# A change to a kernel

A Trainium2 kernel in raw Bass. Each change is traced through the code before it is run; then its result is given, and at the end why.

## The inputs

From the reference program:

~~~python
kernel_name = 'mk_adj_preln_d2_adj_r2_4e5a16'
_drawn_inputs = setup_inputs
def setup_inputs(seed: int=0):
    np.random.seed(seed)
    _w = jnp.asarray
    def _rec_inputs():
        import jax
        import jax.numpy as jnp
        _gk = jax.random.key(seed)
        x = -0.000929 + 1 * jax.random.normal(jax.random.fold_in(_gk, 1), (8192, 128), jnp.float32)
        _w = (1.0 + jnp.arange(8192, dtype=jnp.float32)) ** (-0.5)
        _w = _w / _w.mean()
        _pij = jnp.clip(0.000488281 * _w[:, None] * _w[None, :], 0.0, 1.0)
        _a = jax.random.uniform(jax.random.fold_in(_gk, 2), (8192, 8192)) < _pij
        _a = jnp.logical_or(_a, jnp.eye(8192, dtype=bool))
        _af = _a.astype(jnp.float32)
        _af = _af * jax.random.uniform(jax.random.fold_in(_gk, 3), (8192, 8192), jnp.float32, 0.05, 1)
        adj = _af
        return (x, adj)
    x, adj = _rec_inputs()
    def _L0_gnn_setup():
        import jax, jax.numpy as jnp
        import numpy as np
        CUTOFF = 0.5
        key = jax.random.key(seed)
        k_z, k_d, k_w, k_mu, k_sg = jax.random.split(key, 5)
        N, D_IN, D_OUT = (4096, 128, 128)
        z = jax.random.normal(k_z, (N, D_IN), dtype=jnp.float32)
        dist_matrix = jax.random.uniform(k_d, (N, N), dtype=jnp.float32)
        W = jax.random.normal(k_w, (D_IN, D_OUT), dtype=jnp.float32)
        B = jnp.zeros((D_OUT,), dtype=jnp.float32)
        mu = jax.random.normal(k_mu, (1,), dtype=jnp.float32)
        sigma = jax.random.normal(k_sg, (1,), dtype=jnp.float32)
        return {'z': z, 'dist_matrix': dist_matrix, 'W': W, 'B': B, 'mu': mu, 'sigma': sigma}
    _L0_gnn_all = _L0_gnn_setup()
    _L0_gnn_in = {k: v for k, v in _L0_gnn_all.items() if k in ('W', 'B', 'mu', 'sigma')}
    del _L0_gnn_all
    def _L1_gnn_setup():
        import jax, jax.numpy as jnp
        import numpy as np
        N = 4096
        C_IN = 128
        C_OUT = 128
        key = jax.random.key(seed)
        k1, k2, k3, k4 = jax.random.split(key, 4)
        x = jax.random.normal(k1, (N, C_IN), dtype=jnp.float32)
        adj = jax.random.uniform(k2, (N, N), dtype=jnp.float32)
        mask = jax.random.uniform(k3, (N, N), dtype=jnp.float32)
        W = jax.random.normal(k4, (C_OUT, C_IN), dtype=jnp.float32) * (1.0 / np.sqrt(C_IN))
        return {'x': x, 'adj': adj, 'mask': mask, 'W': W}
    _L1_gnn_all = _L1_gnn_setup()
    _L1_gnn_in = {k: v for k, v in _L1_gnn_all.items() if k in ('W',)}
    del _L1_gnn_all
    return {'x': x, 'adj': adj, 'L0_gnn_W': _L0_gnn_in['W'], 'L0_gnn_B': _L0_gnn_in['B'], 'L0_gnn_mu': _L0_gnn_in['mu'], 'L0_gnn_sigma': _L0_gnn_in['sigma'], 'L1_gnn_W': _L1_gnn_in['W']}
def setup_inputs(seed=0):
    import zlib
    import numpy as np
    out = dict(_drawn_inputs(seed))
    spreads = {'L0_gnn_B': (0.0, 0.8)}
    factors = {'L0_gnn_W': 7.581}
    for name, (base, spread) in spreads.items():
        noise = np.random.default_rng([zlib.crc32(name.encode()), seed]).standard_normal(out[name].shape)
        drawn = base * np.exp(spread * noise) if base else spread * noise
        out[name] = jnp.asarray(drawn.astype(out[name].dtype))
    for name, factor in factors.items():
        out[name] = (out[name] * factor).astype(out[name].dtype)
    return out
~~~

## The kernel

This version passes the check below.

~~~python
from contextlib import ExitStack
import concourse.bass as bass
from concourse import mybir
ALU = mybir.AluOpType
ACT = mybir.ActivationFunctionType
F32 = mybir.dt.float32
F32R = mybir.dt.float32r
P = 128
D = 128
N = 8192
CHUNK = 512
NC = N // CHUNK
G = CHUNK // P
TILE = G * CHUNK
A_RING = 8
S_RING = 7
XA_RING = 4
LN_EPS = 1e-5
CUTOFF = 0.5
TINY = 2.0 ** -60
QUOTA = [0, 10] + [12] * 13
S_STEPS = NC * NC
H2_STEP = 6
END_ROWS = [12, 13, 0, 1, 2, 3, 4, 5, 6, 7, 8, 9, 10, 11, 14, 15]
KEPT = [(12, 12), (12, 13), (13, 13)]
OPEN = 4
LAST = S_STEPS - NC
DENSE_RING = 3
DENSE_SLOT = LAST % S_RING
SPLIT_STEP = {10: 3, 11: 3, 13: 5, 12: 7, 14: 12, 15: 16}
SPLIT_AT = {i: [J for J in SPLIT_STEP if SPLIT_STEP[J] == i] for i in SPLIT_STEP.values()}
SPLIT_ORDER = list(SPLIT_STEP)
EVAC = 3
EVAC_STEPS = 3
WIDE_STEP = 6
EVAC_WIDE = 6
AHEAD = 2
STEAL = 0.5
class Chain:
    def __init__(self, row, sources, final):
        self.row, self.sources, self.final = row, sources, final
class Item:
    def __init__(self, row, source, chain, step):
        self.row, self.source, self.chain, self.step = row, source, chain, step
        self.own = chain is None
def slots_of(c):
    if c == 1:
        n = QUOTA[1]
        first = H2_STEP - 1
        return [first + k * (NC - first) // n for k in range(n)]
    if c < NC - 1:
        n = QUOTA[c]
        return [(2 * k + 1) * NC // (2 * n) for k in range(n)]
    n = NC * NC - 2 * NC + 1 - sum(QUOTA) - len(KEPT)
    return [(2 * k + 1) * NC // (2 * n) for k in range(n)]
def next_chain(c, places, done):
    found = None
    late = c == 1 or places[0] >= H2_STEP
    limit = c if late and c < NC - 1 else c - 1
    for row in range(NC):
        if row == c or row == c - 1 and not late:
            continue
        left = [J for J in range(limit) if (row, J) not in done]
        if not left:
            continue
        key = -(STEAL * (row > c) + 1 / len(left)), -row if row < c else row
        if found is None or key > found[0]:
            found = key, row, left
    return found
def make_plan():
    done, chains, items, order = set(KEPT), [], [], [list(range(NC))]
    for c in range(1, NC):
        places = slots_of(c)
        own = [J for J in range(c) if (c, J) not in done][-len(places):]
        steps = sorted({i for i in places if i < NC})
        own_at = {steps[(2 * k + 1) * len(steps) // (2 * len(own))]: J for k, J in enumerate(own)}
        own_at.pop(max(own_at))
        own_at[NC - 1 if NC - 1 in steps else steps[-1]] = own[-1]
        if c == NC - 1:
            own_at = {J: J for J in own}
        done.update((c, J) for J in own)
        free, picked, taken = [], [], set()
        for i in places:
            if i in own_at and i not in taken:
                taken.add(i)
                picked.append((i, c, own_at[i], None))
            else:
                free.append(i)
        while free:
            _, row, left = next_chain(c, free, done)
            left = left[:len(free)]
            chain = Chain(row, left, False)
            chains.append(chain)
            done.update((row, J) for J in left)
            picked += [(i, row, J, chain) for i, J in zip(free, left)]
            free = free[len(left):]
        rest = iter(J for J in range(NC) if J not in own)
        order.append([own_at[i] if i in own_at else next(rest) for i in range(NC)])
        picked.sort(key=lambda p: p[0])
        if c == NC - 1:
            for i in steps:
                here = [n for n, p in enumerate(picked) if p[0] == i]
                own_here = [n for n in here if picked[n][3] is None]
                if own_here:
                    picked.insert(here[len(here) // 2], picked.pop(own_here[0]))
        items += [Item(row, J, chain, c * NC + i) for i, row, J, chain in picked]
    done -= set(KEPT)
    ends = [Chain(row, [J for J in range(NC) if (row, J) not in done], True) for row in END_ROWS]
    chains += ends
    tail = [(ch, J) for ch in ends[:OPEN] for J in ch.sources[:-1]] + [(ch, ch.sources[-1]) for ch in ends[:OPEN]]
    tail += [(ch, J) for ch in ends[OPEN:] for J in ch.sources]
    items += [Item(ch.row, J, ch, S_STEPS + k) for k, (ch, J) in enumerate(tail)]
    for k, ch in enumerate(chains):
        ch.index = k
        begin = min(it.step for it in items if it.chain is ch)
        ch.wide = begin >= LAST + WIDE_STEP
        ch.bank = (k - len(chains) + NC) % OPEN if ch.wide else k % 2
    return chains, items, order
CHAINS, ITEMS, ORDER = make_plan()
STEPS = ITEMS[-1].step + 1
AT_STEP = [[] for _ in range(STEPS + 8)]
for m, it in enumerate(ITEMS):
    it.m = m
    AT_STEP[it.step].append(it)
LOADS = []
S_LOAD = [None] * S_STEPS
for s in range(STEPS):
    if s < S_STEPS:
        S_LOAD[s] = len(LOADS)
        LOADS.append((s, None))
    for it in AT_STEP[s]:
        if it.own:
            it.load = S_LOAD[s]
            LOADS[it.load] = (s, it)
        else:
            it.load = len(LOADS)
            LOADS.append((None, it))
SPLITS = [it for it in ITEMS if it.step >= LAST + SPLIT_STEP.get(it.source, STEPS) and it.row != it.source
          and it.m % 7 not in (1, 4)]
for it in ITEMS:
    it.split = None
for r, it in enumerate(SPLITS):
    it.split = r
Q_COUNT = {"dve": 0, "act": 0}
for it in ITEMS:
    if it.step >= S_STEPS - NC:
        it.by = "act"
    else:
        it.by = "act" if it.m % (5 if it.step < 4 * NC else 4) == 3 and it.row != it.source else "dve"
    it.late = it.row == it.source and it.step >= S_STEPS - NC
    if it.row == it.source:
        it.by = "dve"
    Q_COUNT[it.by] += 1
    it.squares = Q_COUNT[it.by]
def slot_of(t):
    return t % S_RING if t < LAST else DENSE_SLOT + (t - LAST) % DENSE_RING
for it in ITEMS:
    peers = [x for x in ITEMS if x.chain is it.chain and x.row == it.row]
    it.first, it.last = it is peers[0], it is peers[-1]
LATE = [it.m for it in ITEMS if it.late]
OWN_LAST = {it.row: it.m for it in ITEMS if it.own and it.last}
for ch in CHAINS:
    mine = [it for it in ITEMS if it.chain is ch]
    ch.begin, ch.end, ch.first_m, ch.last_m = mine[0].step, mine[-1].step, mine[0].m, mine[-1].m
    ch.before = [x for x in CHAINS[:ch.index] if x.row == ch.row]
EVENTS = sorted([(ch.end + 2 + (S_STEPS if ch.final else 0), 1, ch.row, ch) for ch in CHAINS]
                + [(NC * (c + 1) + 5, 0, c, None) for c in range(NC)], key=lambda e: e[:3])
BEFORE, LATEST = {}, {}
for _, _, row, ch in EVENTS:
    BEFORE[(row, ch)] = LATEST.get(row)
    LATEST[row] = (row, ch)
def first_item(step):
    return [it.m for it in ITEMS if it.step >= step][0]
EVAC_AFTER, EVAC_AT, TRANSFERS = {}, {}, []
for ch in CHAINS:
    if ch.end + EVAC_STEPS < LAST:
        ch.evac = first_item(ch.end + EVAC_STEPS) - 0.5
        EVAC_AT.setdefault(ch.end + EVAC_STEPS, []).append(ch)
    else:
        ch.evac = max(ch.last_m + (EVAC_WIDE if ch.wide else EVAC), CHAINS[ch.index - 1].evac)
        if ch.wide:
            ch.evac = min([ch.evac] + [o.first_m - AHEAD for o in CHAINS[ch.index + 1:] if o.bank == ch.bank])
        EVAC_AFTER.setdefault(min(ch.evac, len(ITEMS)), []).append(ch)
    TRANSFERS.append((ch.evac + 0.2, 0, ch.index))
    ch.after = [o for o in CHAINS[:ch.index] if o.bank == ch.bank]
for c in range(NC):
    TRANSFERS.append((first_item(NC * (c + 1) + 5) + 0.1, 2, c))
TRANSFERS.sort()
def gnn_program(nc, xT, adjT, W0, B0, mu, sigma, W1T, outT):
    with ExitStack() as ctx:
        def sb(name, shape):
            return ctx.enter_context(nc.sbuf_tensor(name, shape, F32))
        def bank(name):
            return ctx.enter_context(nc.psum_tensor(name, [P, CHUNK], F32))
        def sem(name):
            return ctx.enter_context(nc.semaphore(name))
        h1 = sb("h1", [P, NC * G, D])
        h2 = sb("h2", [P, NC * G, D])
        rings = sb("rings", [P, (A_RING + S_RING) * TILE])
        a_ring, s_ring = 0, A_RING
        rings_at = nc.sbuf_base - 4 * (A_RING + S_RING) * TILE
        h1_at = rings_at - 8 * NC * G * D
        def over(name, shape, place):
            return nc.alloc_sbuf_tensor_at(name, shape, F32R, offset=place)
        def slot_at(ring, slot):
            return rings_at + 4 * (ring + slot) * TILE
        low_ring = [over(f"low{n}", [P, TILE], slot_at(a_ring, n)) for n in range(A_RING)]
        high_ring = [over(f"high{n}", [P, TILE], slot_at(s_ring, (DENSE_SLOT + DENSE_RING + n) % S_RING))
                     for n in range(3)]
        h_parts_at = slot_at(s_ring, (DENSE_SLOT + DENSE_RING + 3) % S_RING)
        h2_high, h2_low = {}, {}
        for n, J in enumerate(SPLIT_ORDER):
            place = h_parts_at + 8 * n * G * D if n < 2 else h1_at + 8 * (n - 2) * G * D
            h2_high[J] = over(f"h2_high{J}", [P, G, D], place)
            h2_low[J] = over(f"h2_low{J}", [P, G, D], place + 4 * G * D)
        x_buf = [sb(f"x_buf{n}", [D, CHUNK]) for n in range(2)]
        xa_buf = [sb(f"xa_buf{n}", [D, CHUNK]) for n in range(XA_RING)]
        node_buf = x_buf + xa_buf[2:]
        square_buf = [sb("square_buf", [D, CHUNK]), xa_buf[0]]
        normed_buf = [sb("normed_buf", [D, CHUNK]), xa_buf[1]]
        y_buf = sb("y_buf", [D, CHUNK])
        rstd_columns = sb("rstd_columns", [P, NC * G])
        bias_rows = sb("bias_rows", [P, D])
        w0 = sb("w0", [D, D])
        w1 = sb("w1", [D, D])
        centre_w = sb("centre_w", [D, D])
        mean_of = sb("mean_of", [D, D])
        eye = sb("eye", [P, P])
        small = sb("small", [P, 16])
        mu_c, sigma_c, inv_mu, neg_2c, var2, inv_var2, neg_k, c_sq, exp_bias, tiny_c, eps_c = (
            small[:, n:n + 1] for n in range(11))
        p_l1 = [bank("p_l1a"), bank("p_l1b")]
        p_own = [bank("p_own0"), bank("p_own1")]
        p_x = [bank("p_x0"), bank("p_x1")]
        p_stat = bank("p_stat")
        p_proj = bank("p_proj")
        p_chain = p_x + [p_own[0], p_l1[0]]
        p_node_stat = [p_stat, p_x[0], p_x[1], p_own[1]]
        p_node_proj = [p_proj, p_own[0]]
        a_loaded = [sem(f"a_loaded{n}") for n in range(A_RING)]
        node_loaded = [sem(f"node_loaded{n}") for n in range(4)]
        x_loaded = [sem("x_loaded0"), sem("x_loaded1")]
        weights_loaded = sem("weights_loaded")
        params_loaded = sem("params_loaded")
        param_step = sem("param_step")
        eye_zeroed = sem("eye_zeroed")
        eye_ready = sem("eye_ready")
        diag_marked = sem("diag_marked")
        premasked = sem("premasked")
        ln_done = sem("ln_done")
        recip_done = sem("recip_done")
        squared = sem("squared")
        sens_done = sem("sens_done")
        s_used = sem("s_used")
        q_plain = sem("q_plain")
        q_by = {"dve": sem("q_by_dve"), "act": sem("q_by_act")}
        late_squared = sem("late_squared")
        q_used = sem("q_used")
        high_ready = sem("high_ready")
        low_ready = sem("low_ready")
        h_high_done = sem("h_high_done")
        h_split = sem("h_split")
        node_centred = sem("node_centred")
        node_squared = sem("node_squared")
        node_var = sem("node_var")
        node_log = sem("node_log")
        node_rstd = sem("node_rstd")
        node_relu = sem("node_relu")
        node_projected = sem("node_projected")
        h1_ready = sem("h1_ready")
        x1_added = sem("x1_added")
        row_centred = sem("row_centred")
        row_squared = sem("row_squared")
        row_var = sem("row_var")
        row_log = sem("row_log")
        row_rstd = sem("row_rstd")
        row_relu = sem("row_relu")
        row_projected = sem("row_projected")
        h2_ready = sem("h2_ready")
        y_ready = sem("y_ready")
        y_stored = sem("y_stored")
        xa_added = sem("xa_added")
        end_loaded = sem("end_loaded")
        end_added = sem("end_added")
        end_stored = sem("end_stored")
        xa_stored = [sem(f"xa_stored{n}") for n in range(XA_RING)]
        def tile(ring, slot):
            return rings[:, (ring + slot) * TILE:(ring + slot + 1) * TILE]
        def block_of(ring, slot, g):
            start = (ring + slot) * TILE + g * CHUNK
            return rings[:, start:start + CHUNK]
        def diagonal(ring, slot):
            start = (ring + slot) * TILE
            v = rings[:, start:start + G * (CHUNK + P)]
            return v.rearrange("p (g n) -> p g n", g=G)[:, :, 0:P]
        HALVES = (slice(0, CHUNK // 2), slice(CHUNK // 2, CHUNK))
        def columns(dram, c):
            return dram[:, c * CHUNK:(c + 1) * CHUNK]
        def a_rounds(load):
            return 16 * (load // A_RING + 1)
        block = ctx.enter_context(nc.Block())
        @block.sync
        def _(sp):
            def load_tile(n):
                if n >= A_RING:
                    s, it = LOADS[n - A_RING]
                    if it is not None:
                        sp.wait_ge(q_used, it.m + 1)
                    else:
                        sp.wait_ge(premasked, s + 1)
                s, it = LOADS[n]
                row, J = (s // NC, ORDER[s // NC][s % NC]) if s is not None else (it.row, it.source)
                sp.dma_start(tile(a_ring, n % A_RING), adjT[row * NC + J, :, :]).then_inc(
                    a_loaded[n % A_RING], 16)
            def load_nodes(n):
                if n >= 4:
                    sp.wait_ge(node_centred, n - 3)
                sp.dma_start(node_buf[n % 4][:, :], columns(xT, n)).then_inc(node_loaded[n % 4], 16)
            def load_residual(c):
                if c < 2:
                    sp.wait_ge(node_centred, NC)
                else:
                    sp.wait_ge(row_centred, c - 1)
                if c == 2:
                    sp.wait_ge(y_stored, 16)
                if c > 2:
                    sp.wait_ge(y_ready, c - 2)
                sp.dma_start(x_buf[c % 2][:, :], columns(xT, c)).then_inc(x_loaded[c % 2], 16)
            load_tile(0)
            load_nodes(0)
            load_nodes(1)
            load_tile(1)
            sp.dma_start(mu_c, mu.partition_broadcast(P)).then_inc(params_loaded, 16)
            sp.dma_start(sigma_c, sigma.partition_broadcast(P)).then_inc(params_loaded, 16)
            load_nodes(2)
            sp.dma_start(w0[:, :], W0).then_inc(weights_loaded, 16)
            sp.dma_start(w1[:, :], W1T).then_inc(weights_loaded, 16)
            sp.dma_start(bias_rows[:, :], B0.partition_broadcast(P)).then_inc(weights_loaded, 16)
            n = 2
            for s in range(STEPS):
                c, i = divmod(s, NC)
                if s == NC + 1:
                    load_residual(0)
                if i == 9 and 1 <= c < NC:
                    load_residual(c)
                if s < S_STEPS and S_LOAD[s] >= n:
                    load_tile(S_LOAD[s])
                    n = S_LOAD[s] + 1
                for it in AT_STEP[s]:
                    if it.load >= n:
                        load_tile(it.load)
                        n = it.load + 1
                if s + 1 < NC and s >= 2:
                    load_nodes(s + 1)
            last = CHAINS[-1]
            before = BEFORE[(last.row, last)][1]
            sp.wait_ge(y_stored, 16 * NC)
            if before is not None:
                sp.wait_ge(xa_stored[before.index % XA_RING], 16 * (before.index // XA_RING + 1))
            sp.dma_start(y_buf[:, :], columns(outT, last.row)).then_inc(end_loaded, 16)
            sp.wait_ge(end_added, 1)
            sp.dma_start(columns(outT, last.row)[:, HALVES[0]], y_buf[:, HALVES[0]]).then_inc(end_stored, 16)
        @block.tensor
        def _(pe):
            def l1(t):
                c, i = divmod(t, NC)
                J = ORDER[c][i]
                if c == 0:
                    pe.wait_ge(h1_ready, J + 1)
                if i == 0 and c >= 2:
                    pe.wait_ge(x1_added, c - 1)
                pe.wait_ge(sens_done, t + 1)
                for g in range(G):
                    last = pe.matmul(p_l1[c % 2][:, :], h1[:, J * G + g, :], block_of(s_ring, slot_of(t), g),
                                     start=(i == 0 and g == 0), stop=(i == NC - 1 and g == G - 1))
                last.then_inc(s_used, 1)
            def l2_split(it):
                out = p_own[it.row % 2] if it.own else p_chain[it.chain.bank]
                pe.wait_ge(h_split, SPLIT_ORDER.index(it.source) + 1)
                pe.wait_ge(low_ready, it.split + 1)
                for g in range(G):
                    high = high_ring[it.split % 3][:, g * CHUNK:(g + 1) * CHUNK]
                    low = low_ring[it.load % A_RING][:, g * CHUNK:(g + 1) * CHUNK]
                    h_high, h_low = h2_high[it.source][:, g, :], h2_low[it.source][:, g, :]
                    pe.matmul(out[:, :], h_high, high, start=(it.first and g == 0), stop=False)
                    pe.matmul(out[:, :], h_high, low, start=False, stop=False)
                    last = pe.matmul(out[:, :], h_low, high, start=False, stop=(it.last and g == G - 1))
                last.then_inc(q_used, 1)
            def l2(it):
                if it.first and it.own:
                    if it.row >= 3:
                        pe.wait_ge(y_ready, it.row - 2)
                elif it.first and it.chain.after:
                    pe.wait_ge(xa_added, it.chain.after[-1].index + 1)
                elif it.first and it.chain.bank == 2:
                    pe.wait_ge(y_ready, NC - 2)
                elif it.first and it.chain.bank == 3:
                    pe.wait_ge(x1_added, NC - 1)
                if it.split is not None:
                    l2_split(it)
                    return
                pe.wait_ge(h2_ready, it.source + 1)
                pe.wait_ge(q_by[it.by], it.squares)
                out = p_own[it.row % 2] if it.own else p_chain[it.chain.bank]
                for g in range(G):
                    last = pe.matmul(out[:, :], h2[:, it.source * G + g, :], block_of(a_ring, it.load % A_RING, g),
                                     start=(it.first and g == 0), stop=(it.last and g == G - 1))
                last.then_inc(q_used, 1)
            def centre_nodes(n):
                pe.wait_ge(node_loaded[n % 4], 16 * (n // 4 + 1))
                if n >= 4:
                    pe.wait_ge(node_rstd, n - 3)
                pe.matmul(p_node_stat[n % 4][:, :], centre_w[:, :], node_buf[n % 4][:, :], start=True,
                          stop=True).then_inc(node_centred, 1)
            def node_variances(n):
                pe.wait_ge(node_squared, n + 1)
                for g in range(G):
                    last = pe.matmul(p_node_stat[n % 4][:, g:g + 1],
                                     square_buf[n % 2][:, g * P:(g + 1) * P], mean_of[:, 0:1],
                                     start=True, stop=True)
                last.then_inc(node_var, 1)
            def project_nodes(n):
                pe.wait_ge(node_relu, n + 1)
                if n == 0:
                    pe.wait_ge(weights_loaded, 48)
                if n >= 2:
                    pe.wait_ge(h1_ready, n - 1)
                for g in range(G):
                    last = pe.matmul(p_node_proj[n % 2][:, g * P:(g + 1) * P],
                                     normed_buf[n % 2][:, g * P:(g + 1) * P], w0[:, :],
                                     start=True, stop=True)
                last.then_inc(node_projected, 1)
            def centre_row(c):
                pe.wait_ge(x1_added, c + 1)
                if c >= 1:
                    pe.wait_ge(row_rstd, c)
                pe.matmul(p_stat[:, :], centre_w[:, :], x_buf[c % 2][:, :], start=True,
                          stop=True).then_inc(row_centred, 1)
            def variance_row(c):
                pe.wait_ge(row_squared, c + 1)
                for g in range(G):
                    last = pe.matmul(p_stat[:, g:g + 1], square_buf[0][:, g * P:(g + 1) * P], mean_of[:, 0:1],
                                     start=True, stop=True)
                last.then_inc(row_var, 1)
            def project_row(c):
                pe.wait_ge(row_relu, c + 1)
                if c >= 1:
                    pe.wait_ge(h2_ready, c)
                for g in range(G):
                    last = pe.matmul(p_proj[:, g * P:(g + 1) * P],
                                     normed_buf[0][:, g * P:(g + 1) * P], w1[:, :],
                                     start=True, stop=True)
                last.then_inc(row_projected, 1)
            pe.wait_ge(param_step, 4)
            centre_nodes(0)
            for s in range(NC):
                if s + 1 < NC:
                    centre_nodes(s + 1)
                if s >= 2:
                    project_nodes(s - 2)
                if s >= 4:
                    l1(s - 4)
                node_variances(s)
            project_nodes(NC - 2)
            l1(NC - 4)
            project_nodes(NC - 1)
            for t in range(NC - 3, NC):
                l1(t)
            for s in range(NC + 3, STEPS + 8):
                c, i = divmod(s, NC)
                if i == 4 and NC - 1 <= c <= NC:
                    centre_row(c - 1)
                if i == 6 and NC - 1 <= c <= NC:
                    project_row(c - 1)
                    if c == NC:
                        variance_row(c - 1)
                if s - 3 < S_STEPS:
                    l1(s - 3)
                if i == 3 and c < NC - 1:
                    centre_row(c - 1)
                if i == 4 and c < NC - 1:
                    project_row(c - 1)
                if s - 1 < STEPS:
                    for it in AT_STEP[s - 1]:
                        l2(it)
                if i == 4 and c < NC - 1 or i == 6 and c == NC - 1:
                    variance_row(c - 1)
        @block.vector
        def _(dve):
            steps = [0]
            def small_step(instruction):
                steps[0] += 1
                instruction.then_inc(param_step, 1)
                dve.wait_ge(param_step, steps[0])
            dve.memset(eye[:, :], 0.0).then_inc(eye_zeroed, 1)
            small_step(dve.memset(tiny_c, TINY))
            small_step(dve.memset(mean_of[:, :], 1.0 / D))
            small_step(dve.memset(eps_c, LN_EPS))
            dve.wait_ge(eye_ready, 1)
            small_step(dve.tensor_tensor(centre_w[:, :], eye[:, :], mean_of[:, :], ALU.subtract))
            def constants():
                dve.wait_ge(params_loaded, 32)
                small_step(dve.reciprocal(inv_mu, mu_c))
                small_step(dve.tensor_scalar(neg_2c, inv_mu, -2.0, None, ALU.mult))
                small_step(dve.tensor_tensor(var2, sigma_c, sigma_c, ALU.mult))
                small_step(dve.tensor_scalar(var2, var2, 2.0, None, ALU.mult))
                small_step(dve.reciprocal(inv_var2, var2))
                small_step(dve.tensor_scalar(neg_k, inv_var2, -1.0, None, ALU.mult))
                small_step(dve.tensor_tensor(c_sq, inv_mu, inv_mu, ALU.mult))
                small_step(dve.tensor_tensor(exp_bias, c_sq, neg_k, ALU.mult))
            marks = [0]
            def add_eye(ring, slot):
                d = diagonal(ring, slot)
                return dve.tensor_tensor(d, d, eye[:, :].unsqueeze(1).to_broadcast([P, G, P]), ALU.add)
            def premask(t):
                c, i = divmod(t, NC)
                load = S_LOAD[t]
                slot = load % A_RING
                dve.wait_ge(a_loaded[slot], a_rounds(load))
                if ORDER[c][i] == c:
                    add_eye(a_ring, slot).then_inc(diag_marked, 1)
                    marks[0] += 1
                    dve.wait_ge(diag_marked, marks[0])
                if t >= LAST + DENSE_RING:
                    dve.wait_ge(s_used, t - DENSE_RING + 1)
                elif t >= S_RING:
                    dve.wait_ge(s_used, t - S_RING + 1)
                dve.scalar_tensor_tensor(out=tile(s_ring, slot_of(t)), in0=tile(a_ring, slot), scalar=CUTOFF,
                                         in1=tile(a_ring, slot), op0=ALU.is_lt,
                                         op1=ALU.mult).then_inc(premasked, 1)
            def square(t):
                dve.wait_ge(recip_done, t + 1)
                v = tile(s_ring, slot_of(t))
                dve.scalar_tensor_tensor(out=v, in0=v, scalar=neg_2c, in1=v, op0=ALU.add,
                                         op1=ALU.mult).then_inc(squared, 1)
            plain = [0]
            def square_adj(it):
                slot = it.load % A_RING
                dve.wait_ge(a_loaded[slot], a_rounds(it.load))
                if it.own:
                    dve.wait_ge(premasked, LOADS[it.load][0] + 1)
                a = tile(a_ring, slot)
                squares = dve.tensor_tensor(a, a, a, ALU.mult)
                if it.row == it.source:
                    squares.then_inc(q_plain, 1)
                    plain[0] += 1
                    dve.wait_ge(q_plain, plain[0])
                    squares = add_eye(a_ring, slot)
                squares.then_inc(q_by["dve"], 1)
            def add_late_eye(it):
                dve.wait_ge(late_squared, LATE.index(it.m) + 1)
                add_eye(a_ring, it.load % A_RING).then_inc(q_by["dve"], 1)
            def halves(it):
                squares = tile(a_ring, it.load % A_RING)
                high = high_ring[it.split % 3]
                dve.wait_ge(q_by[it.by], it.squares)
                if it.split < 3:
                    dve.wait_ge(s_used, LAST)
                else:
                    dve.wait_ge(q_used, SPLITS[it.split - 3].m + 1)
                dve.tensor_copy(high[:, :], squares).then_inc(high_ready, 1)
                dve.wait_ge(high_ready, it.split + 1)
                dve.tensor_tensor(low_ring[it.load % A_RING][:, :], squares, high[:, :].bitcast(F32),
                                  ALU.subtract).then_inc(low_ready, 1)
            def split_h2(J):
                n = SPLIT_ORDER.index(J)
                dve.wait_ge(s_used, LAST if n < 2 else LAST + 2 * (n - 1))
                dve.wait_ge(h2_ready, J + 1)
                rows = slice(J * G, (J + 1) * G)
                dve.tensor_copy(h2_high[J][:, :, :], h2[:, rows, :]).then_inc(h_high_done, 1)
                dve.wait_ge(h_high_done, n + 1)
                dve.tensor_tensor(h2_low[J][:, :, :], h2[:, rows, :], h2_high[J][:, :, :].bitcast(F32),
                                  ALU.subtract).then_inc(h_split, 1)
            def relu_nodes(n):
                dve.wait_ge(node_centred, n + 1)
                if n >= 2:
                    dve.wait_ge(node_projected, n - 1)
                dve.tensor_scalar(normed_buf[n % 2][:, :], p_node_stat[n % 4][:, :], 0.0, None,
                                  ALU.max).then_inc(node_relu, 1)
            def keep_h1(n):
                dve.wait_ge(node_projected, n + 1)
                dve.wait_ge(node_rstd, n + 1)
                if n == 0:
                    dve.wait_ge(weights_loaded, 48)
                for g in range(G):
                    block_n = n * G + g
                    last = dve.scalar_tensor_tensor(
                        out=h1[:, block_n, :], in0=p_node_proj[n % 2][:, g * P:(g + 1) * P],
                        scalar=rstd_columns[:, block_n:block_n + 1], in1=bias_rows[:, :],
                        op0=ALU.mult, op1=ALU.add)
                last.then_inc(h1_ready, 1)
            def add_x1(c):
                dve.wait_ge(s_used, (c + 1) * NC)
                dve.wait_ge(x_loaded[c % 2], 16 * (c // 2 + 1))
                dve.tensor_tensor(x_buf[c % 2][:, :], p_l1[c % 2][:, :], x_buf[c % 2][:, :],
                                  ALU.add).then_inc(x1_added, 1)
            def relu_row(c):
                dve.wait_ge(row_centred, c + 1)
                if c >= 1:
                    dve.wait_ge(row_projected, c)
                dve.tensor_scalar(normed_buf[0][:, :], p_stat[:, :], 0.0, None,
                                  ALU.max).then_inc(row_relu, 1)
            def keep_h2(c):
                dve.wait_ge(row_projected, c + 1)
                dve.wait_ge(row_rstd, c + 1)
                scale = rstd_columns[:, c * G:(c + 1) * G].unsqueeze(2).to_broadcast([P, G, D])
                dve.tensor_tensor(h2[:, c * G:(c + 1) * G, :],
                                  p_proj[:, :].rearrange("p (g n) -> p g n", g=G), scale,
                                  ALU.mult).then_inc(h2_ready, 1)
            def add_y(c):
                dve.wait_ge(x1_added, c + 1)
                if c >= 2:
                    dve.wait_ge(y_stored, 16 * c)
                dve.wait_ge(q_used, OWN_LAST[c] + 1)
                dve.tensor_tensor(y_buf[:, :], p_own[c % 2][:, :], x_buf[c % 2][:, :],
                                  ALU.add).then_inc(y_ready, 1)
            def add_chain(ch):
                k = ch.index
                buf = xa_buf[k % XA_RING]
                if ch is CHAINS[-1]:
                    dve.wait_ge(end_loaded, 16)
                    dve.wait_ge(q_used, ch.last_m + 1)
                    for half in HALVES:
                        dve.tensor_tensor(y_buf[:, half], p_chain[ch.bank][:, half], y_buf[:, half],
                                          ALU.add).then_inc(end_added, 1)
                    return
                dve.wait_ge(q_used, ch.last_m + 1)
                if k >= XA_RING:
                    dve.wait_ge(xa_stored[k % XA_RING], 16 * (k // XA_RING))
                elif k >= 2:
                    dve.wait_ge(node_centred, NC)
                dve.tensor_copy(buf[:, :], p_chain[ch.bank][:, :]).then_inc(xa_added, 1)
            def row_steps(c, i):
                if c > NC:
                    return
                fast, end = c < NC - 1, c == NC
                if i == (4 if end else 3):
                    add_x1(c - 1)
                if i == (4 if fast else 6 if end else 5):
                    relu_row(c - 1)
                if i == (5 if end else 5) and c >= 2:
                    add_y(c - 1)
                if i == (6 if fast else 8 if end else 8):
                    keep_h2(c - 1)
                    if c == NC:
                        split_h2(NC - 1)
            for s in range(STEPS + 8):
                c, i = divmod(s, NC)
                if 2 <= s < S_STEPS + 2:
                    square(s - 2)
                dense = LAST <= s < S_STEPS
                if s < S_STEPS and not dense:
                    premask(s)
                if c >= 1:
                    row_steps(c, i)
                for ch in EVAC_AT.get(s, []):
                    add_chain(ch)
                for J in SPLIT_AT.get(s - LAST, []):
                    if s < S_STEPS:
                        split_h2(J)
                for it in AT_STEP[s]:
                    if dense and it is AT_STEP[s][0]:
                        premask(s)
                    if it.by == "dve" and not it.late:
                        square_adj(it)
                    if it.m and ITEMS[it.m - 1].late:
                        add_late_eye(ITEMS[it.m - 1])
                    if it.m and ITEMS[it.m - 1].split is not None:
                        halves(ITEMS[it.m - 1])
                    for ch in EVAC_AFTER.get(it.m, []):
                        add_chain(ch)
                    if it.m == len(ITEMS) - 1:
                        if it.late:
                            add_late_eye(it)
                        if it.split is not None:
                            halves(it)
                        for ch in EVAC_AFTER.get(it.m + 1, []):
                            add_chain(ch)
                if 3 <= s < NC + 3:
                    keep_h1(s - 3)
                if s < NC:
                    relu_nodes(s)
                    if s == 1:
                        constants()
        @block.scalar
        def _(act):
            act.preload_act_table_set("natural_log_exp_and_others")
            act.wait_ge(param_step, 3)
            def log(t):
                act.wait_ge(premasked, t + 1)
                v = tile(s_ring, slot_of(t))
                act.activation(v, v, ACT.Ln, bias=tiny_c).then_inc(ln_done, 1)
            def reciprocal(t):
                act.wait_ge(ln_done, t + 1)
                v = tile(s_ring, slot_of(t))
                act.activation(v, v, ACT.Exp, scale=-1.0).then_inc(recip_done, 1)
            def sensitivity(t):
                act.wait_ge(squared, t + 1)
                v = tile(s_ring, slot_of(t))
                act.activation(v, v, ACT.Exp, bias=exp_bias, scale=neg_k).then_inc(sens_done, 1)
            def square_adj(it):
                slot = it.load % A_RING
                act.wait_ge(a_loaded[slot], a_rounds(it.load))
                if it.own:
                    act.wait_ge(premasked, LOADS[it.load][0] + 1)
                a = tile(a_ring, slot)
                squares = act.activation(a, a, ACT.Square)
                if it.late:
                    squares.then_inc(late_squared, 1)
                else:
                    squares.then_inc(q_by["act"], 1)
            def square_nodes(n):
                act.wait_ge(node_relu, n + 1)
                if n >= 2:
                    act.wait_ge(node_var, n - 1)
                act.activation(square_buf[n % 2][:, :], p_node_stat[n % 4][:, :],
                               ACT.Square).then_inc(node_squared, 1)
            def rstd_nodes(n):
                v = rstd_columns[:, n * G:(n + 1) * G]
                act.wait_ge(node_var, n + 1)
                act.activation(v, p_node_stat[n % 4][:, 0:G], ACT.Ln, bias=eps_c).then_inc(node_log, 1)
                act.wait_ge(node_log, n + 1)
                act.activation(v, v, ACT.Exp, scale=-0.5).then_inc(node_rstd, 1)
            def square_row(c):
                act.wait_ge(row_relu, c + 1)
                if c >= 1:
                    act.wait_ge(row_var, c)
                act.activation(square_buf[0][:, :], p_stat[:, :], ACT.Square).then_inc(row_squared, 1)
            def rstd_row(c):
                act.wait_ge(row_var, c + 1)
                if c == 0:
                    act.wait_ge(h1_ready, NC)
                v = rstd_columns[:, c * G:(c + 1) * G]
                act.activation(v, p_stat[:, 0:G], ACT.Ln, bias=eps_c).then_inc(row_log, 1)
                act.wait_ge(row_log, c + 1)
                act.activation(v, v, ACT.Exp, scale=-0.5).then_inc(row_rstd, 1)
            def row_steps(s):
                c, i = divmod(s, NC)
                fast = c < NC - 1
                if i == (4 if fast else 5) and c <= NC:
                    square_row(c - 1)
                if i == (5 if fast else 7) and c <= NC:
                    rstd_row(c - 1)
            for s in range(STEPS + 8):
                c, i = divmod(s, NC)
                if 1 <= s < S_STEPS + 1:
                    reciprocal(s - 1)
                if s == 2:
                    act.wait_ge(param_step, 12)
                dense = LAST <= s < S_STEPS
                if 2 <= s < S_STEPS + 2:
                    sensitivity(s - 2)
                if s < S_STEPS and not dense:
                    log(s)
                if c >= 1:
                    row_steps(s)
                for it in AT_STEP[s]:
                    if it.by == "act" or it.late:
                        square_adj(it)
                if dense:
                    log(s)
                if s < NC:
                    square_nodes(s)
                if 1 <= s < NC + 1:
                    rstd_nodes(s - 1)
            act.wait_ge(end_added, 2)
            act.dma_start(columns(outT, CHAINS[-1].row)[:, HALVES[1]], y_buf[:, HALVES[1]]).then_inc(end_stored, 16)
            act.wait_ge(end_stored, 32)
            for k in range(XA_RING):
                act.wait_ge(xa_stored[k], 16 * len(CHAINS[k:-1:XA_RING]))
            act.wait_ge(y_stored, 16 * NC)
        @block.gpsimd
        def _(pool):
            pool.wait_ge(eye_zeroed, 1)
            pool.affine_select(out=eye[:, :], in_=eye[:, :], compare_op=ALU.not_equal, fill=1.0, base=0,
                               pattern=[[-1, P]], channel_multiplier=1).then_inc(eye_ready, 1)
            def wait_before(row, ch):
                if BEFORE[(row, ch)] is None:
                    return ALU.bypass
                _, other = BEFORE[(row, ch)]
                if other is None:
                    pool.wait_ge(y_stored, 16 * (row + 1))
                else:
                    pool.wait_ge(xa_stored[other.index % XA_RING], 16 * (other.index // XA_RING + 1))
                return ALU.add
            def store_y(c):
                if c == 0:
                    pool.wait_ge(x1_added, 1)
                else:
                    pool.wait_ge(y_ready, c)
                how = wait_before(c, None)
                pool.dma_start(columns(outT, c), (x_buf[0] if c == 0 else y_buf)[:, :],
                               accum_op=how).then_inc(y_stored, 16)
            def store_chain(ch):
                pool.wait_ge(xa_added, ch.index + 1)
                how = wait_before(ch.row, ch)
                pool.dma_start(columns(outT, ch.row), xa_buf[ch.index % XA_RING][:, :],
                               accum_op=how).then_inc(xa_stored[ch.index % XA_RING], 16)
            for _, kind, n in TRANSFERS:
                if kind == 0:
                    if CHAINS[n] is not CHAINS[-1]:
                        store_chain(CHAINS[n])
                else:
                    store_y(n)
def kernel(x, adj, L0_gnn_W, L0_gnn_B, L0_gnn_mu, L0_gnn_sigma, L1_gnn_W):
    import numpy as np
    import concourse.bacc as bacc
    from concourse.bass_utils import run_bass_kernel_spmd
    tiles = np.asarray(adj).reshape(NC, CHUNK, NC, G, P).transpose(0, 2, 4, 3, 1)
    arrays = {
        "xT": np.ascontiguousarray(np.asarray(x).T),
        "adjT": np.ascontiguousarray(tiles).reshape(NC * NC, P, TILE),
        "W0": np.ascontiguousarray(L0_gnn_W),
        "B0": np.ascontiguousarray(L0_gnn_B),
        "mu": np.ascontiguousarray(L0_gnn_mu),
        "sigma": np.ascontiguousarray(L0_gnn_sigma),
        "W1T": np.ascontiguousarray(np.asarray(L1_gnn_W).T),
    }
    nc = bacc.Bacc("TRN2", target_bir_lowering=False, num_devices=1)
    args = [nc.dram_tensor(name, a.shape, mybir.dt.from_np(a.dtype), kind="ExternalInput").ap()
            for name, a in arrays.items()]
    outT = nc.dram_tensor("outT", (D, N), F32, kind="ExternalOutput").ap()
    gnn_program(nc, *args, outT)
    r = run_bass_kernel_spmd(nc, [arrays], core_ids=[0])
    return np.ascontiguousarray(r.results[0]["outT"].T)
~~~

## The check

Each version is built for the chip and then run in the instruction-level simulator with its race detector on. The run must end, and the outputs must be finite and agree with the reference within bounds. A version can fail by a data race, a semaphore race, a deadlock, NaN or inf, wrong values, a read of memory that it has not written, or a refusal by the build. The simulator fills memory that was never written with NaN and refuses most reads of bytes that still belong to an earlier tile.

## Change 1, to the kernel above

~~~diff
--- before.py
+++ after.py
@@ -136,7 +136,7 @@
             it.load = len(LOADS)
             LOADS.append((None, it))
 SPLITS = [it for it in ITEMS if it.step >= LAST + SPLIT_STEP.get(it.source, STEPS) and it.row != it.source
-          and it.m % 7 not in (1, 4)]
+          and it.m % 3 != 0]
 for it in ITEMS:
     it.split = None
 for r, it in enumerate(SPLITS):
@@ -245,6 +245,8 @@
         param_step = sem("param_step")
         eye_zeroed = sem("eye_zeroed")
         eye_ready = sem("eye_ready")
+        first_marked = sem("first_marked")
+        first_premasked = sem("first_premasked")
         diag_marked = sem("diag_marked")
         premasked = sem("premasked")
         ln_done = sem("ln_done")
@@ -297,7 +299,7 @@
         def columns(dram, c):
             return dram[:, c * CHUNK:(c + 1) * CHUNK]
         def a_rounds(load):
-            return 16 * (load // A_RING + 1)
+            return 16 * (load // A_RING + (G if load % A_RING == 0 else 1))
         block = ctx.enter_context(nc.Block())
         @block.sync
         def _(sp):
@@ -326,8 +328,10 @@
                 if c > 2:
                     sp.wait_ge(y_ready, c - 2)
                 sp.dma_start(x_buf[c % 2][:, :], columns(xT, c)).then_inc(x_loaded[c % 2], 16)
-            load_tile(0)
             load_nodes(0)
+            for g in range(G):
+                sp.dma_start(block_of(a_ring, 0, g),
+                             adjT[0, :, g * CHUNK:(g + 1) * CHUNK]).then_inc(a_loaded[0], 16)
             load_nodes(1)
             load_tile(1)
             sp.dma_start(mu_c, mu.partition_broadcast(P)).then_inc(params_loaded, 16)
@@ -512,6 +516,16 @@
             def add_eye(ring, slot):
                 d = diagonal(ring, slot)
                 return dve.tensor_tensor(d, d, eye[:, :].unsqueeze(1).to_broadcast([P, G, P]), ALU.add)
+            def premask_first():
+                for g in range(G):
+                    dve.wait_ge(a_loaded[0], 16 * (g + 1))
+                    v = block_of(a_ring, 0, g)
+                    marks = v[:, g * P:(g + 1) * P]
+                    dve.tensor_tensor(marks, marks, eye[:, :], ALU.add).then_inc(first_marked, 1)
+                    dve.wait_ge(first_marked, g + 1)
+                    piece = dve.scalar_tensor_tensor(out=block_of(s_ring, 0, g), in0=v, scalar=CUTOFF, in1=v,
+                                                     op0=ALU.is_lt, op1=ALU.mult)
+                    piece.then_inc(first_premasked if g < G - 1 else premasked, 1)
             def premask(t):
                 c, i = divmod(t, NC)
                 load = S_LOAD[t]
@@ -649,7 +663,9 @@
                 if 2 <= s < S_STEPS + 2:
                     square(s - 2)
                 dense = LAST <= s < S_STEPS
-                if s < S_STEPS and not dense:
+                if s == 0:
+                    premask_first()
+                elif s < S_STEPS and not dense:
                     premask(s)
                 if c >= 1:
                     row_steps(c, i)
@@ -686,6 +702,15 @@
         def _(act):
             act.preload_act_table_set("natural_log_exp_and_others")
             act.wait_ge(param_step, 3)
+            def log_first():
+                for g in range(G):
+                    if g < G - 1:
+                        act.wait_ge(first_premasked, g + 1)
+                    else:
+                        act.wait_ge(premasked, 1)
+                    v = block_of(s_ring, 0, g)
+                    piece = act.activation(v, v, ACT.Ln, bias=tiny_c)
+                piece.then_inc(ln_done, 1)
             def log(t):
                 act.wait_ge(premasked, t + 1)
                 v = tile(s_ring, slot_of(t))
@@ -750,7 +775,9 @@
                 dense = LAST <= s < S_STEPS
                 if 2 <= s < S_STEPS + 2:
                     sensitivity(s - 2)
-                if s < S_STEPS and not dense:
+                if s == 0:
+                    log_first()
+                elif s < S_STEPS and not dense:
                     log(s)
                 if c >= 1:
                     row_steps(s)
~~~

### Trace

1. The diff, hunk by hunk.
   - `SPLITS` now selects by `it.m % 3 != 0`. It touches `it.split`, `high_ring`, `low_ready`, `high_ready`.
   - Two new semaphores, `first_marked` and `first_premasked`.
   - `a_rounds` adds `G` instead of 1 when `load % A_RING == 0`. It touches the waits on `a_loaded[0]`.
   - On sync, `load_tile(0)` becomes four DMAs of one 512-column block each, into A slot 0, all on `a_loaded[0]`.
   - New `premask_first` on vector: A slot 0 in, S slot 0 out, with `first_marked`, `first_premasked`, `premasked`.
   - The vector loop calls it at `s == 0`.
   - New `log_first` on scalar: S slot 0, `ln_done`.
   - The scalar loop calls it at `s == 0`.

2. Does the new split choice upset the ring of three high tiles? In `halves`, `dve.wait_ge(q_used, SPLITS[it.split - 3].m + 1)` runs at iteration m+1. New members run 1, 2, 4, 5, 7, 8: 5 looks back to 1, 7 to 2, 8 to 4, so the distance is 4 or 5. The old residues 0, 2, 3, 5, 6 give 5-0, 6-2, 7-3, 9-5, so also 4 or 5. Items dropped by the row or step test only lengthen the distance.

3. Can that wait form a cycle in the tail? Remaining end work is row 12: sources 12, 13, 14, 15; row 13: 13, 14, 15; other rows up to 14: 14, 15; row 15: 15. The first four chains contribute seven items before any source 15, so source 15 first appears at k = 7. `split_h2(NC - 1)` is issued at step 264 (k = 8), ahead of that step's items. The halves issued by then concern items up to k = 6 and look back at least four items, so none needs source 15 done. No cycle. A wide chain's bank is evacuated by `o.first_m - AHEAD`, before any halves that look back to the new chain.

4. Item data under the new choice: an item with `split` None takes the plain path on `q_by`, and a split one waits `low_ready` at `it.split + 1`. Splits stay in item order on vector and on tensor, so the counts agree. Both paths compute the same product, a split item as high and low parts, so the result should stay close.

5. `a_rounds` counts. Slot 0 receives 4 × 16 = 64 for load 0, then 16 per later round. Load 0 gives 16·(0+4) = 64; load 8 gives 16·(1+4) = 80; load 16 gives 96. The totals agree. Slots 1 to 7 keep 16 per round. `n = 2` at the start of the loop still skips loads 0 and 1.

6. Geometry of the pieces. `adjT[0, :, g * CHUNK:(g + 1) * CHUNK]` is [128, 512], as is `block_of(a_ring, 0, g)`. `ORDER[0][0]` is 0, so tile 0 is on the diagonal. `diagonal` steps 512+128 elements per g, which is column g·128 of block g, the same as `v[:, g * P:(g + 1) * P]`. The four additions cover the four diagonal pieces. `marks[0]` stays 0 and `diag_marked` is not touched, so the next diagonal tile waits for 1 correctly.

7. Now the waits on the pieces. The writers are:
   `sp.dma_start(block_of(a_ring, 0, g), ...).then_inc(a_loaded[0], 16)` for g = 0..3.
   Only `load_nodes(0)` precedes them, and no wait stands between them. All four can be in flight at once on one semaphore.
   The reader is `dve.wait_ge(a_loaded[0], 16 * (g + 1))`, at 16, 32, 48, 64.
   Question: does 16 mean that block 0 has landed? Each 128-partition copy runs on 16 DMA engines, each posting its own +1. The Trainium skill's page on DMA says that completion is not FIFO per issuing engine. It also warns that, when two DMAs in flight share a semaphore, an intermediate threshold can be filled by the later DMA's early engine completions.

8. By hand for g = 0: engines 0 to 14 finish block 0 (15), while engine 0 also finishes block 1 (+1). The semaphore reads 16 with engine 15's partitions 92–95 and 124–127 of block 0 still arriving. The vector engine then passes the wait, adds the eye and masks block 0. The waits at 32 and 48 have the same defect. The wait at 64 is sound, since it is the total. Nothing closes the first three: issue order on the sync queue is not completion order, and no semaphore is private to a piece.

9. Is there an intermediate wait of this kind in the printed passing code? `weights_loaded` is waited at 48 for three DMAs, `params_loaded` at 32 for two, `end_stored` at 32 for two: all full totals. `y_stored` and `xa_stored` step by 16, but each store depends on a buffer refilled only after the previous store. `node_loaded` and the old `a_loaded` had one DMA in flight per semaphore. The new waits are the first at a partial sum.

10. Remaining places. In `premask_first`, the mask reads `marks` after `first_marked` reaches g+1, so that read-after-write is ordered. The output S slot 0 is fresh, and `eye_ready` was waited earlier on vector. `first_premasked` reaches 3 and the fourth piece raises `premasked` to 1, matching `log_first`'s waits of 1, 2, 3 and then `premasked` 1. `ln_done` rises on the fourth Ln; ScalarE is a strict FIFO by the Trainium skill, so the earlier pieces precede it. Load 8 waits `premasked` 1, after the fourth mask. By then slot 0's pieces have all landed through the wait at 64.

11. Operands: vector and scalar work on SBUF fp32 with a 128-column eye, all legal shapes. Two more semaphores are added, and no buffer.

12. Weighing. The build should accept the program, no cycle appears, and the counts close. The fault expected is the set of waits at 16, 32 and 48 on `a_loaded[0]`, which increments of different unordered DMAs can meet. It is present at the very first tile on every schedule, since the four DMAs are always issued without a wait between them. Read as memory, the same fault is an unordered access to block 0, but the semaphore wait itself is what the detector should name first. The forecast is a semaphore race, with a small chance that the simulator treats these DMAs on one queue as finishing in order.

Verdict before the run: it fails with a semaphore race (chance of passing: 9 in 100).

### Result

The version failed with a semaphore race.

~~~text
SemaphoreRace: DVE (I-4785) waits for semaphore $100 a_loaded0 >= 16, which can be met by SP (I-76) (incremented it to 16) and also by SP (I-79) (incremented it to 64): on hardware the wait may pass after either.
~~~

## Trying a fix

Steps 7 and 8 found this fault. The message's I-4785 is the wait of `premask_first` at 16 on `a_loaded0`; SP's I-76 and I-79 raise it to 16 and 64, likely pieces 0 and 3. Each piece in flight needs its own semaphore.

~~~diff
--- before.py
+++ after.py
@@ -246,4 +246,5 @@
         eye_zeroed = sem("eye_zeroed")
         eye_ready = sem("eye_ready")
+        first_loaded = [sem(f"first_loaded{g}") for g in range(G - 1)] + [a_loaded[0]]
         first_marked = sem("first_marked")
         first_premasked = sem("first_premasked")
@@ -300,5 +301,5 @@
             return dram[:, c * CHUNK:(c + 1) * CHUNK]
         def a_rounds(load):
-            return 16 * (load // A_RING + (G if load % A_RING == 0 else 1))
+            return 16 * (load // A_RING + 1)
         block = ctx.enter_context(nc.Block())
         @block.sync
@@ -332,5 +333,5 @@
             for g in range(G):
                 sp.dma_start(block_of(a_ring, 0, g),
-                             adjT[0, :, g * CHUNK:(g + 1) * CHUNK]).then_inc(a_loaded[0], 16)
+                             adjT[0, :, g * CHUNK:(g + 1) * CHUNK]).then_inc(first_loaded[g], 16)
             load_nodes(1)
             load_tile(1)
@@ -519,5 +520,5 @@
             def premask_first():
                 for g in range(G):
-                    dve.wait_ge(a_loaded[0], 16 * (g + 1))
+                    dve.wait_ge(first_loaded[g], 16)
                     v = block_of(a_ring, 0, g)
                     marks = v[:, g * P:(g + 1) * P]
~~~

Each wait at 16 can now be met only by its own piece. Piece 3 keeps `a_loaded[0]`, so load 8 brings it to 32 and the old `a_rounds` fits; load 8 is issued after `premasked` reaches 1, hence after all four waits. Three semaphores are added. The remaining risk is a fault hidden behind this one, in the four-piece Ln under one `ln_done` or in the new split choice; both trace as ordered. Chance of passing: 89 in 100.

The patched version passed the check.

The pass confirms the cure: every piece still starts on its own, the waits at 16 have one DMA each, and nothing is given up, though three semaphores are added. Both risks named in the forecast, the Ln pieces under one `ln_done` and the new split choice, passed only in this one run together, so neither hunk is proven alone. The patched version was not run on a chip. The printed code shows no other place to mend.

## Why change 1 failed

The rule comes from the Trainium skill's DMA page: up to 16 engines each post +1, completion is not FIFO per issuing engine, and one semaphore is needed per in-flight slot. Before the change, load 0 was one DMA, and load 8 into the same slot waited for `premasked`, so slot 0 never had two loads in flight.

On a chip. The old sum could be reached by fifteen increments from block 0 and one from block 1 while part of block 0 is still stale (not run).

The trace in hindsight. Steps 7 and 8 decided it.

Step 9 is false in "each store depends on a buffer refilled only after the previous store". `store_y(0)` reads `x_buf[0]`, `store_y(1)` reads `y_buf`, and `add_y` waits on `y_stored` only `if c >= 2`. What orders these two is the Pool queue: by `make_plan`, the first chain is row 0, and its `wait_before` waits for `y_stored` 16 before store 1 is issued.

The other recounted numbers stand: split distances of 4 or 5, seven items before source 15, 64 then 80 for slot 0 in the failing version.

The result settles step 12's doubt: the checker does not take the increments of these DMAs, though on one queue, as landing on `a_loaded[0]` in order. The pass of the patched version answers the suspicions closed in steps 2, 3 and 10 for the simulator only.

To carry over. When several DMAs in flight together raise one semaphore, for example because one load is cut so that compute can start on the first piece, check that no wait uses a partial sum of that semaphore; only the full total is safe there.
